# A change to a kernel

A Trainium2 kernel in raw Bass. Each change is traced through the code before it is run; then its result is given, and at the end why.

## The kernel

This version passes the check below. Parts that the changes do not touch are left out, as marked.

~~~python
from contextlib import ExitStack, contextmanager
import concourse.bass as bass
from concourse import mybir
F32 = mybir.dt.float32
F32R = mybir.dt.float32r
ALU = mybir.AluOpType
ACT = mybir.ActivationFunctionType
AX = mybir.AxisListType
P = 128
D = 512
KT = D // P
T = 4096
NB = 512
S = 3202
ST = -(-S // P)
SPAD = ST * P
LN_EPS = 1e-5
def f32(ap):
    return ap.bitcast(F32)
@contextmanager
def phase(nc, name):
    with ExitStack() as ctx:
        sems = []
        def sb(n, shape, dt):
            return ctx.enter_context(nc.sbuf_tensor(f"{name}_{n}", shape, dt))
        def ps(n, shape):
            return ctx.enter_context(nc.psum_tensor(f"{name}_{n}", shape, F32))
        def sem(n):
            sems.append(nc.alloc_semaphore(f"{name}_{n}"))
            return sems[-1]
        yield ctx, sb, ps, sem
    nc.clear_and_free_semaphores(sems)
    nc.all_engine_barrier()
def split_weights(nc, sem, name, jobs):
    PIECE = 2048
    pieces = []
    for src, hi, lo in jobs:
# ... lines 38 to 41 left out
        stage = inner.enter_context(nc.sbuf_tensor(f"{name}_stage", [P, 2, PIECE], F32))
        loaded = [sem(f"w_loaded{i}") for i in range(2)]
        hi_done, lo_done = sem("w_hi_done"), sem("w_lo_done")
        block = inner.enter_context(nc.Block())
        @block.sync
        def _(sp):
            for i, (src, _, _, w) in enumerate(pieces):
                if i >= 2:
                    sp.wait_ge(lo_done, i - 1)
                sp.dma_start(stage[:, i % 2, 0:w], src).then_inc(loaded[i % 2], 16)
        @block.scalar
        def _(act):
            for i, (_, hi, _, w) in enumerate(pieces):
                act.wait_ge(loaded[i % 2], 16 * (i // 2 + 1))
                act.activation(hi, stage[:, i % 2, 0:w], ACT.Copy).then_inc(hi_done, 1)
        @block.vector
        def _(dve):
            for i, (_, hi, lo, w) in enumerate(pieces):
                dve.wait_ge(loaded[i % 2], 16 * (i // 2 + 1))
                dve.wait_ge(hi_done, i + 1)
                dve.tensor_tensor(lo, stage[:, i % 2, 0:w], f32(hi), ALU.subtract).then_inc(lo_done, 1)
def rows(w, width):
    return [w[k * P:(k + 1) * P, 0:width] for k in range(w.shape[0] // P)]
def weight(nc, ctx, name, kt, width):
    hi = ctx.enter_context(nc.sbuf_tensor(f"{name}_hi", [P, kt, width], F32R))
    lo = ctx.enter_context(nc.sbuf_tensor(f"{name}_lo", [P, kt, width], F32R))
    return hi, lo
def weight_jobs(w, dram):
    return [(src, w[0][:, k, :], w[1][:, k, :]) for k, src in enumerate(rows(dram, dram.shape[1]))]
def project(nc, name, x, tokens, weights, outs, ln=None, places=None):
    RING = 4
    full, rest = divmod(tokens, NB)
    rest_pad = -(-rest // P) * P
    BLOCKS = full + (rest > 0)
    LOOPS = (full - 1) // 2
    def products(width):
        found = []
        for src, wname, kind, dst in outs:
            if kind == "heads":
                found += [(src, wname, kind, dst, t) for t in range(width // P)]
            else:
                found += [(src, wname, kind, dst, m) for m in range(weights[wname].shape[1] // P)]
        return found
# ... lines 85 to 101 left out
        split_weights(nc, sem, name, [j for n, w in weights.items() for j in weight_jobs(W[n], w)])
# ... lines 103 to 108 left out
            std, rstd = sb("std", [P, NB], F32), sb("rstd", [P, NB], F32)
            gb = sb("gb", [P, 2, KT], F32)
            eps = sb("eps", [P, 1], F32)
            inv_d, inv_dr = sb("inv_d", [P, P], F32), sb("inv_dr", [P, P], F32R)
            mean, var = ps("mean", [P, NB]), ps("var", [P, NB])
        out = [sb(f"out{i}", [P, 1024], F32R) for i in range(RING)]
        prod = [ps(f"prod{i}", [P, NB]) for i in range(RING)]
        x_loaded = [sem(f"x_loaded{i}") for i in range(2)]
        const_loaded, consts_done = sem("const_loaded"), sem("consts_done")
# ... lines 118 to 143 left out
        block = ctx.enter_context(nc.Block())
# ... lines 145 to 198 left out
            def deviation(n, j):
                w = width(n)[0]
                act.wait_ge(stats_done, n * 2 + 2)
                act.activation(std[:, 0:w], var[:, 0:w], ACT.Sqrt, bias=eps[:, 0:1]).then_inc(act_steps, 1)
# ... lines 203 to 239 left out
            def centre(n, j):
                w = width(n)[0]
                dve.wait_ge(stats_done, n * 2 + 1)
                step(n, XC, dve.tensor_tensor(xc[:, :, 0:w], xt[j][:, :, 0:w],
                                              mean[:, 0:w].unsqueeze(1).to_broadcast([P, KT, w]), ALU.subtract), False)
# ... lines 245 to 322 left out
class Layout:
    def __init__(self, hd):
        self.hd = hd
# ... lines 326 to 347 left out
        tiles = [[t for i in b for _, t in self.slots[i] if not isinstance(t, tuple)] for b in self.batches]
# ... lines 349 to 358 left out
    def chunk(self, c):
        half, at = (1 - c % 2, c // 2) if self.HALVES == 2 else (0, c)
# ... lines 361 to 364 left out
    def __init__(self, pair, k, qb, j, half, starts=False, next_k=None, next2_k=None, first=False, last=False,
                 final_head=False, last_two=False):
        self.final_head, self.last_two = final_head, last_two
        self.pair, self.k, self.qb, self.j = pair, k, qb, j
# ... lines 369 to 379 left out
def attention(nc, name, H, hd, q, k, v, row, acc_out, sums_out):
    SCALE = float(hd) ** -0.5
    L = Layout(hd)
    ROWS, HALVES, C, ROW = L.ROWS, L.HALVES, L.C, L.data
    SIDE, SUMS, NBATCH = L.SIDE, L.SUMS, L.NBATCH
    APART = SUMS == 1
# ... lines 386 to 389 left out
    with phase(nc, name) as (ctx, sb, ps, sem):
# ... lines 391 to 398 left out
        if APART:
            ones = sb("ones", [P, 1], F32)
            added, total = sb("added", [P, 2, NB], F32), sb("total", [P, NB], F32)
        score = [ps(f"score{i}", [P, NB]) for i in range(3)]
        mscore = [ps(f"mscore{i}", [P, NB]) for i in range(UNIT_BANKS)]
        acc = ps("acc", [P, NB])
# ... lines 405 to 417 left out
        def items(eng):
            def pair(p, first, last):
# ... lines 420 to 444 left out
        for i in range(2):
            FILLS.append((vt[i][:], 0.0))
            for half in range(HALVES):
                at = half * ROWS + ROW // 32 * 32
# ... lines 449 to 459 left out
        block = ctx.enter_context(nc.Block())
        @block.sync
        def _(sp):
            def load_kv(h, kk):
                rows = bass.ds(h * hd, hd)
                for half in range(HALVES):
                    for i, part in enumerate((0, 1, 0)):
                        at = half * ROWS + i * hd
# ... lines 468 to 471 left out
            def load_q(tile, n, loaded):
                for half in range(HALVES):
                    for i, part in enumerate((0, 0, 1)):
                        at = half * ROWS + i * hd
                        sp.dma_start(f32(tile[at:at + hd, :]),
                                     q_items[bass.ds(n, 1), part].rearrange("o r c -> (o r) c")).then_inc(loaded, 16)
            def move_row(n, j, use):
# ... lines 479 to 481 left out
                for half in range(HALVES):
                    at = half * ROWS + ROW
                    sp.dma_start(f32(qt[j][at:at + 1, :]), row[j:j + 1, :]).then_inc(row_loaded[j], 16)
            def store(h, qb, j, n):
# ... lines 486 to 490 left out
                for i in range(SUMS):
                    at = 3 * 32 if APART else i * 32 + hd
# ... lines 493 to 523 left out
        def _(pool):
            for it in items(pool) if APART else ():
                base = it.n * ADDS
                for i in range(1, 8):
                    pool.wait_ge(exp_done, it.n * ST + 3 * i + 3)
                    if i == 1:
                        if not it.first:
                            pool.wait_ge(add_done, base)
                        pool.tensor_tensor(added[:], prob[:, 1:3], prob[:, 4:6], ALU.add).then_inc(add_done, 1)
                    else:
                        pool.wait_ge(add_done, base + i - 1)
                        pool.tensor_tensor(added[:], added[:], prob[:, 3 * i + 1:3 * i + 3],
                                           ALU.add).then_inc(add_done, 1)
                pool.wait_ge(exp_done, it.n * ST + ST)
                pool.wait_ge(add_done, base + 7)
                pool.tensor_tensor(added[:, 0], added[:, 0], prob[:, 24], ALU.add).then_inc(add_done, 1)
                pool.tensor_tensor(added[0:LAST_KEYS, 1], added[0:LAST_KEYS, 1], prob[0:LAST_KEYS, 25],
                                   ALU.add).then_inc(add_done, 1)
                pool.wait_ge(add_done, base + 9)
                if not it.first:
                    pool.wait_ge(pv_done, it.n * NBATCH)
                pool.tensor_tensor(total[:], added[:, 0], added[:, 1], ALU.add).then_inc(add_done, 1)
        @block.scalar
        def _(act):
            def copy_acc(n, j, use):
                act.wait_ge(pv_done, n * NBATCH + NBATCH)
                act.wait_ge(acc_stored[j], use * STORED)
                act.activation(acc_sb[j][0:ACC_ROWS, :], acc[0:ACC_ROWS, :], ACT.Copy).then_inc(acc_copied, 1)
            def exp(it, t):
                act.wait_ge(score_done, it.n * ST + t + 1)
                if t in L.opens and not it.first:
                    b = L.opens[t]
                    act.wait_ge(pv_done, it.n * NBATCH - NBATCH + b + 1)
                    if APART:
                        last = max(L.batches[b][-1], 1)
                        act.wait_ge(add_done, it.n * ADDS - ADDS + (last if b < NBATCH - 1 else ADDS))
                act.activation(prob[:, t], score[SCORES[it.j][t]][:], ACT.Exp, scale=SCALE).then_inc(exp_done, 1)
            for it in items(act):
                for s in range(GROUPS):
                    if s == L.copy_at and not it.first:
                        copy_acc(it.n - 1, 1 - it.j, it.prev_use)
                    exp(it, 2 * s)
                    exp(it, 2 * s + 1)
                if it.last:
                    copy_acc(it.n, it.j, it.use)
        @block.vector
        def _(dve):
            def maximum(n, j, use, u):
# ... lines 572 to 574 left out
                dve.tensor_reduce(maxes[j][:, t, c:c + 1], mscore[u % UNIT_BANKS][:, 0:wide], AX.X,
                                  ALU.max).then_inc(unit_read, 1)
                if u == UNITS - 1:
# ... lines 578 to 580 left out
                    dve.tensor_reduce(negmax[j][:], maxes[j][:], AX.X, ALU.max, negate=True).then_inc(neg_done, 1)
# ... lines 582 to 591 left out
            for u in range(L.early):
                maximum(1, 1, 0, u)
            for it in items(dve):
# ... lines 595 to 600 left out
        @block.tensor
        def _(pe):
            def unit(n, j, kk, u):
# ... lines 604 to 606 left out
                half, at, wide = L.chunk(c)
                r = half * ROWS
                pe.matmul(mscore[u % UNIT_BANKS][:, 0:wide], qm[j][r:r + ROW, t:NB:NB // P],
                          kt[kk][r:r + ROW, at:at + wide], start=True, stop=True).then_inc(unit_done, 1)
# ... lines 611 to 618 left out
            def weigh(n, kk, b):
# ... lines 620 to 622 left out
                for i in L.batches[b]:
                    for c, what in L.slots[i]:
                        after = [x for later in L.slots[i + 1:] for x, _ in later if x == c]
                        if isinstance(what, tuple):
                            if what[0] == "sum":
                                pe.wait_ge(add_done, n * ADDS + ADDS)
                            mm = pe.matmul(acc[c * 32:c * 32 + 1, :], ones[:],
                                           total[:] if what[0] == "sum" else prob[:, what[1]],
                                           start=(i == 0), stop=not after)
                            continue
                        half, at = L.key_tile(what)
                        mm = pe.matmul(acc[c * 32:c * 32 + 32, :], vt[kk][:, half * (ST // HALVES) + at, :],
                                       prob[:, what], start=(i == 0), stop=not after)
                mm.then_inc(pv_done, 1)
# ... lines 637 to 641 left out
            for u in range(L.early):
                unit(1, 1, 0, u)
            def due(it, t):
                for ahead, u in units_of(it, t):
# ... lines 646 to 648 left out
                    if u == 0:
                        pe.wait_ge(qm_loaded[it.j], (it.use + 2) * LOADS)
                        if it.opens_next:
                            pe.wait_ge(k_loaded[it.next2_k], (it.pair + it.k + 1) * LOADS)
                    unit(it.n + 2, it.j, it.next2_k, u)
            for it in items(pe):
                for s in range(GROUPS):
# ... lines 656 to 662 left out
                    if s in L.at:
                        b, last = L.at[s]
                        if last and not it.first:
                            weigh(it.n - 1, it.prev_k, b)
                        elif not last:
                            if b == 0 and it.starts_head:
                                pe.wait_ge(v_loaded[it.k], (it.pair + 1) * 16)
                            weigh(it.n, it.k, b)
                if it.last:
                    for b, last in L.at.values():
                        if last:
                            weigh(it.n, it.k, b)
def blocks_of(eng):
    B = T // NB
# ... lines 677 to 681 left out
TERMS = ((0, 0), (0, 1), (1, 0))
def feature_tiles(ap, n):
    return ap.rearrange("(k p) t -> p k t", p=P)[:, :, bass.ds(n * NB, NB)]
def output_projection(nc, name, acc, sums, recips, x, wo, bo, out):
    KO = wo.shape[0] // P
    H = sums.shape[1]
    hd = wo.shape[0] // H
    HT = P // hd
    SIDE, SUMS = acc.shape[0], sums.shape[0]
    LOAD = 16 * (SIDE + H)
    spread = [t.rearrange("h (c t) -> (h c) t", c=P // H) for t in [sums[i] for i in range(SUMS)] + [recips]]
    with phase(nc, name) as (ctx, sb, ps, sem):
        WO = weight(nc, ctx, f"{name}_wo", KO, D)
        split_weights(nc, sem, name, weight_jobs(WO, wo))
        biaso = sb("biaso", [P, KT], F32)
        part = [sb(f"part{i}", [P, SIDE + 1, KO, NB], F32) for i in range(2)]
        total = sb("total", [P, SUMS, H * T // P], F32)
        oh = [sb(f"oh{i}", [P, KO, NB], F32R) for i in range(2)]
        ol = [sb(f"ol{i}", [P, KO, NB], F32R) for i in range(2)]
        xin = [sb(f"xin{i}", [P, KT, NB], F32) for i in range(2)]
        xout = [sb(f"xout{i}", [P, KT, NB], F32) for i in range(2)]
        prod = [[ps(f"prod{i}{m}", [P, NB]) for m in range(KT)] for i in range(2)]
        const_loaded, sums_loaded = sem("const_loaded"), sem("sums_loaded")
        total_done, recip_done, recips_stored = sem("total_done"), sem("recip_done"), sem("recips_stored")
        acc_loaded = [sem(f"acc_loaded{i}") for i in range(2)]
        x_loaded = [sem(f"x_loaded{i}") for i in range(2)]
        stored = [sem(f"stored{i}") for i in range(2)]
        sum_done, o_done, hi_done, lo_done = sem("sum_done"), sem("o_done"), sem("hi_done"), sem("lo_done")
        prod_done, added = sem("prod_done"), [sem(f"added{i}") for i in range(2)]
        block = ctx.enter_context(nc.Block())
        @block.sync
        def _(sp):
            if bo is not None:
                sp.dma_start(biaso[:], bo[:, :]).then_inc(const_loaded, 16)
            def load_acc(n, j):
                for i in range(SIDE):
                    sp.dma_start(part[j][:, i], feature_tiles(acc[i], n)).then_inc(acc_loaded[j], 16)
            def load_recips(n, j):
                for h in range(H):
                    at = h % HT * hd
                    sp.dma_start(part[j][at:at + hd, SIDE, h // HT, :],
                                 recips[h:h + 1, bass.ds(n * NB, NB)].broadcast_to([hd, NB])).then_inc(acc_loaded[j], 16)
            def load_x(n, j):
                sp.dma_start(xin[j][:], feature_tiles(x, n)).then_inc(x_loaded[j], 16)
            for i in range(SUMS):
                sp.dma_start(total[:, i], spread[i]).then_inc(sums_loaded, 16)
            for j in range(2):
                load_acc(j, j)
                load_x(j, j)
            sp.wait_ge(recip_done, 1)
            sp.dma_start(spread[SUMS], total[:, 0]).then_inc(recips_stored, 16)
            sp.wait_ge(recips_stored, 16)
            for j in range(2):
                load_recips(j, j)
            for n, j, i, more, two in blocks_of(sp):
                if two:
                    sp.wait_ge(lo_done, n + 1)
                    load_acc(n + 2, j)
                    load_recips(n + 2, j)
# ... lines 741 to 743 left out
                sp.dma_start(feature_tiles(out, n), xout[j][:]).then_inc(stored[j], 16)
            for j in range(2):
                sp.wait_ge(stored[j], T // NB // 2 * 16)
        @block.vector
        def _(dve):
            def normalise(n, j, i):
                dve.wait_ge(acc_loaded[j], i * LOAD + LOAD)
                for s in range(1, SIDE):
                    dve.tensor_tensor(part[j][:, 0], part[j][:, 0], part[j][:, s], ALU.add).then_inc(sum_done, 1)
                    dve.wait_ge(sum_done, n * (SIDE - 1) + s)
                dve.tensor_tensor(part[j][:, 0], part[j][:, 0], part[j][:, SIDE], ALU.mult).then_inc(o_done, 1)
            def split(n, j):
                dve.wait_ge(hi_done, n + 1)
                dve.tensor_tensor(ol[j][:], part[j][:, 0], f32(oh[j][:]), ALU.subtract).then_inc(lo_done, 1)
            def add(n, j, i):
# ... lines 759 to 761 left out
                for m in range(KT):
                    if bo is not None:
                        dve.scalar_tensor_tensor(xout[j][:, m], prod[j][m][:], biaso[:, m:m + 1], xin[j][:, m],
                                                 ALU.add, ALU.add).then_inc(added[j], 1)
                    else:
                        dve.tensor_tensor(xout[j][:, m], prod[j][m][:], xin[j][:, m], ALU.add).then_inc(added[j], 1)
            if bo is not None:
                dve.wait_ge(const_loaded, 16)
            dve.wait_ge(sums_loaded, 16 * SUMS)
            for i in range(1, SUMS):
                dve.tensor_tensor(total[:, 0], total[:, 0], total[:, i], ALU.add).then_inc(total_done, 1)
                dve.wait_ge(total_done, i)
            dve.reciprocal(total[:, 0], total[:, 0]).then_inc(recip_done, 1)
            normalise(0, 0, 0)
            split(0, 0)
            for n, j, i, more, _ in blocks_of(dve):
                if more:
                    normalise(n + 1, 1 - j, i + j)
                    split(n + 1, 1 - j)
                add(n, j, i)
        @block.scalar
        def _(act):
            def split(n, j):
                act.wait_ge(o_done, n + 1)
                act.activation(oh[j][:], part[j][:, 0], ACT.Copy).then_inc(hi_done, 1)
            split(0, 0)
            for n, j, _, more, _ in blocks_of(act):
                if more:
                    act.wait_ge(prod_done, n)
                    split(n + 1, 1 - j)
        @block.tensor
        def _(pe):
            for n, j, i, _, _ in blocks_of(pe):
                pe.wait_ge(lo_done, n + 1)
                pe.wait_ge(added[j], i * KT)
                for d in range(KT):
                    for t, (k, a, c) in enumerate([(k, a, c) for k in range(KO) for a, c in TERMS]):
                        mm = pe.matmul(prod[j][d][:], WO[a][:, k, d * P:(d + 1) * P], (oh, ol)[c][j][:, k],
                                       start=(t == 0), stop=(t == 3 * KO - 1))
                mm.then_inc(prod_done, 1)
def feed_forward(nc, name, x, w1, b1, func, w2, b2, out):
    F = w1.shape[1]
    FT = F // P
    HALF = FT // 2
    with phase(nc, name) as (ctx, sb, ps, sem):
        W1, W2 = weight(nc, ctx, f"{name}_w1", KT, F), weight(nc, ctx, f"{name}_w2", FT, D)
        split_weights(nc, sem, name, weight_jobs(W1, w1) + weight_jobs(W2, w2))
        bias1, bias2 = sb("bias1", [P, FT], F32), sb("bias2", [P, KT], F32)
        X = [sb(f"X{i}", [P, KT, NB], F32) for i in range(2)]
        xh = [sb(f"xh{i}", [P, KT, NB], F32R) for i in range(2)]
        xl = [sb(f"xl{i}", [P, KT, NB], F32R) for i in range(2)]
        y = sb("y", [P, KT, NB], F32)
        h = [sb(f"h{i}", [P, NB], F32) for i in range(2)]
        hh = [sb(f"hh{i}", [P, NB], F32R) for i in range(2)]
        hl = [sb(f"hl{i}", [P, NB], F32R) for i in range(2)]
        hp = [ps(f"hp{i}", [P, NB]) for i in range(2)]
        yp = [ps(f"yp{m}", [P, NB]) for m in range(KT)]
        const_loaded = sem("const_loaded")
        x_loaded = [sem(f"x_loaded{i}") for i in range(2)]
        xh_done, xl_done = sem("xh_done"), sem("xl_done")
        hp_done = [sem(f"hp_done{i}") for i in range(2)]
        h_done = [sem(f"h_done{i}") for i in range(2)]
        hh_done = [sem(f"hh_done{i}") for i in range(2)]
        hl_done = [sem(f"hl_done{i}") for i in range(2)]
        used = [sem(f"used{i}") for i in range(2)]
        y_done, stored = sem("y_done"), sem("stored")
        block = ctx.enter_context(nc.Block())
        def hidden(n, j, more):
            return [(n, j, m) for m in range(1, FT)] + ([(n + 1, 1 - j, 0)] if more else [])
# ... lines 831 to 835 left out
        @block.sync
        def _(sp):
            sp.dma_start(bias1[:], b1[:, :]).then_inc(const_loaded, 16)
            sp.dma_start(bias2[:], b2[:, :]).then_inc(const_loaded, 16)
            for j in range(2):
                sp.dma_start(X[j][:], feature_tiles(x, j)).then_inc(x_loaded[j], 16)
            for n, j, _, _, two in blocks_of(sp):
                sp.wait_ge(y_done, (n + 1) * KT)
                if two:
                    sp.dma_start(X[j][:], feature_tiles(x, n + 2)).then_inc(x_loaded[j], 16)
                sp.dma_start(feature_tiles(out, n), y[:]).then_inc(stored, 16)
            sp.wait_ge(stored, T // NB * 16)
        @block.scalar
        def _(act):
            def split(j, i, k):
                if k == 0:
                    act.wait_ge(x_loaded[j], i * 16 + 16)
                act.activation(xh[j][:, k], X[j][:, k], ACT.Copy).then_inc(xh_done, 1)
            def tile(n, m):
                b, before = uses(n, m)
                act.wait_ge(hp_done[b], before + 1)
                act.wait_ge(hl_done[b], before)
                act.activation(h[b][:], hp[b][:], func, bias=bias1[:, m:m + 1]).then_inc(h_done[b], 1)
                act.wait_ge(h_done[b], before + 1)
                act.wait_ge(used[b], before)
                act.activation(hh[b][:], h[b][:], ACT.Copy).then_inc(hh_done[b], 1)
            act.wait_ge(const_loaded, 32)
            for k in range(KT):
                split(0, 0, k)
            tile(0, 0)
            for n, j, i, more, _ in blocks_of(act):
                for nn, _, m in hidden(n, j, more):
                    for k in SPLIT_AT.get(m, ()) if more else ():
                        split(1 - j, i + j, k)
                    tile(nn, m)
        @block.vector
        def _(dve):
            def split(n, j, k):
                dve.wait_ge(xh_done, n * KT + k + 1)
                dve.tensor_tensor(xl[j][:, k], X[j][:, k], f32(xh[j][:, k]), ALU.subtract).then_inc(xl_done, 1)
            def tile(n, m):
                b, before = uses(n, m)
                dve.wait_ge(hh_done[b], before + 1)
                dve.tensor_tensor(hl[b][:], h[b][:], f32(hh[b][:]), ALU.subtract).then_inc(hl_done[b], 1)
            dve.wait_ge(const_loaded, 32)
            for k in range(KT):
                split(0, 0, k)
            tile(0, 0)
            for n, j, _, more, _ in blocks_of(dve):
                for nn, _, m in hidden(n, j, more):
                    for k in SPLIT_AT.get(m, ()) if more else ():
                        split(n + 1, 1 - j, k)
                    tile(nn, m)
                dve.wait_ge(used[(FT - 1) % 2], n * HALF + HALF)
                dve.wait_ge(stored, n * 16)
                for m in range(KT):
                    dve.scalar_tensor_tensor(y[:, m], yp[m][:], bias2[:, m:m + 1], X[j][:, m],
                                             ALU.add, ALU.add).then_inc(y_done, 1)
        @block.tensor
        def _(pe):
            def hidden_tile(n, j, m):
                b, before = uses(n, m)
                if m == 0:
                    pe.wait_ge(xl_done, (n + 1) * KT)
                pe.wait_ge(h_done[b], before)
                for t, (k, a, c) in enumerate([(k, a, c) for k in range(KT) for a, c in TERMS]):
                    mm = pe.matmul(hp[b][:], W1[a][:, k, m * P:(m + 1) * P], (xh, xl)[c][j][:, k],
                                   start=(t == 0), stop=(t == 3 * KT - 1))
                mm.then_inc(hp_done[b], 1)
            def use_hidden(n, m):
                b, before = uses(n, m)
                pe.wait_ge(hl_done[b], before + 1)
                if m == 0:
                    pe.wait_ge(y_done, n * KT)
                for a, c in TERMS:
                    for d in range(KT):
                        mm = pe.matmul(yp[d][:], W2[a][:, m, d * P:(d + 1) * P], (hh, hl)[c][b][:],
                                       start=(m == 0 and (a, c) == (0, 0)), stop=(m == FT - 1 and (a, c) == (1, 0)))
                mm.then_inc(used[b], 1)
            hidden_tile(0, 0, 0)
            for n, j, _, more, _ in blocks_of(pe):
                for nn, jj, m in hidden(n, j, more):
                    hidden_tile(nn, jj, m)
# ... lines 919 to 924 stand in the diff
        return nc.dram_tensor(n, shape, F32).ap()
    q, k, v, acc, sums, recips = [], [], [], [], [], []
    for i, (H, hd) in enumerate((L0, L1)):
        q.append(scratch(f"q{i}", [H, QB, 2, hd, NB]))
        k.append(scratch(f"k{i}", [2, H * hd, SPAD]))
        v.append(scratch(f"v{i}", [H, P, ST, hd]))
# ... lines 931 to 937 stand in the diff
            {"k0": a["L0_xattn_W_k"], "v0": a["L0_xattn_W_v"], "k1": a["L1_xattn_Wkv"][:, 0:D], "v1": a["L1_xattn_Wkv"][:, D:2 * D]},
            [("raw", "k0", "rows", k[0]), ("raw", "v0", "heads", v[0]),
             ("ln", "k1", "rows", k[1]), ("ln", "v1", "heads", v[1])],
            ln=(a["L1_xattn_ln_kv_g"], a["L1_xattn_ln_kv_b"]),
# ... lines 942 to 955 stand in the diff
    import numpy as np
    import concourse.bacc as bacc
    from concourse.bass_utils import run_bass_kernel_spmd
    nc = bacc.Bacc("TRN2", target_bir_lowering=False, num_devices=1)
    arrays, aps = {}, {}
    for name, value in inputs.items():
        a = np.asarray(value)
        if name in ("x", "ctx_1024"):
            a = a[0]
        if a.ndim == 1:
            a = a.reshape(-1, P)
        if name in TRANSPOSED or value.ndim == 1:
            a = a.T
        a = np.ascontiguousarray(a)
        arrays[f"in_{name}"] = a
        aps[name] = nc.dram_tensor(f"in_{name}", a.shape, mybir.dt.from_np(a.dtype), kind="ExternalInput").ap()
    out = nc.dram_tensor("out_t", (D, T), F32, kind="ExternalOutput").ap()
    build(nc, aps, out)
    r = run_bass_kernel_spmd(nc, [arrays], core_ids=[0])
    return np.ascontiguousarray(r.results[0]["out_t"].T)[None]
~~~

## The check

Each version is built for the chip and then run in the instruction-level simulator with its race detector on. The run must end, and the outputs must be finite and agree with the reference within bounds. A version can fail by a data race, a semaphore race, a deadlock, NaN or inf, wrong values, a read of memory that it has not written, or a refusal by the build. The simulator fills memory that was never written with NaN and refuses most reads of bytes that still belong to an earlier tile.

## Change 1, to the kernel above

~~~diff
--- before.py
+++ after.py
@@ -919,6 +919,361 @@
                     use_hidden(n, m - 1 if m else FT - 1)
                 if not more:
                     use_hidden(n, FT - 1)
+def middle(nc, name, acc, sums, recips, x, wo, w1, b1, w2, b2, gamma, beta, wq, x1, q):
+    H, BLOCKS, HT = sums.shape[1], T // NB, KT
+    hd = P // H
+    SIDE = acc.shape[0]
+    QH, QD = q.shape[0], q.shape[3]
+    HEADS = P // QD
+    spread = [t.rearrange("h (c t) -> (h c) t", c=P // H) for t in [sums[i] for i in range(SIDE)] + [recips]]
+    with phase(nc, name) as (ctx, sb, ps, sem):
+        WO, W1, W2 = weight(nc, ctx, f"{name}_wo", 1, D), weight(nc, ctx, f"{name}_w1", KT, D), weight(
+            nc, ctx, f"{name}_w2", HT, D)
+        WQ = weight(nc, ctx, f"{name}_wq", KT, D)
+        bias1, bias2, gb = sb("bias1", [P, HT], F32), sb("bias2", [P, KT], F32), sb("gb", [P, 2, KT], F32)
+        biasq, eps, inv_d = sb("biasq", [P, KT], F32), sb("eps", [P, 1], F32), sb("inv_d", [P, P], F32)
+        total = sb("total", [P, SIDE, H * T // P], F32)
+        part = sb("part", [P, SIDE + 1, NB], F32)
+        oh, ol = sb("oh", [P, NB], F32R), sb("ol", [P, NB], F32R)
+        xin, X = sb("xin", [P, KT, NB], F32), sb("X", [P, KT, NB], F32)
+        xh, xl = sb("xh", [P, KT, NB], F32R), sb("xl", [P, KT, NB], F32R)
+        h = [sb(f"h{i}", [P, NB], F32) for i in range(2)]
+        hh, hl = sb("hh", [P, HT, NB], F32R), sb("hl", [P, HT, NB], F32R)
+        y, yc, sq = sb("y", [P, KT, NB], F32), sb("yc", [P, KT, NB], F32), sb("sq", [P, KT, NB], F32)
+        ych, ycl = sb("ych", [P, KT, NB], F32R), sb("ycl", [P, KT, NB], F32R)
+        pair, ysum, sqsum = sb("pair", [P, 2, NB], F32), sb("ysum", [P, NB], F32), sb("sqsum", [P, NB], F32)
+        std, rstd = sb("std", [P, NB], F32), sb("rstd", [P, NB], F32)
+        scaled = [sb(f"scaled{i}", [P, NB], F32) for i in range(2)]
+        qout = sb("qout", [P, KT, 2, NB], F32R)
+        prod = [ps(f"prod{i}", [P, NB]) for i in range(KT)]
+        mean, var = ps("mean", [P, NB]), ps("var", [P, NB])
+        early = [f32(qout[:, i:i + 2]).rearrange("p a b c -> p (a b) c") for i in (0, 2)]
+        staged = {"wo": (std[:].unsqueeze(1), WO), "w1": (y[:], W1), "w2": (early[0], W2)}
+        gained_wq = early[1]
+        sums_loaded, const_loaded = sem("sums_loaded"), sem("const_loaded")
+        w_loaded = {n: sem(f"{n}_loaded") for n in ("wo", "w1", "w2", "wq")}
+        w_hi, w_lo = sem("w_hi"), sem("w_lo")
+        consts_done, total_done, recip_done, recips_stored = (
+            sem("consts_done"), sem("total_done"), sem("recip_done"), sem("recips_stored"))
+        gained, biasq_made, biasq_done = sem("gained"), sem("biasq_made"), sem("biasq_done")
+        acc_loaded, xin_loaded = sem("acc_loaded"), sem("xin_loaded")
+        sum_done, o_done, oh_done, ol_done = sem("sum_done"), sem("o_done"), sem("oh_done"), sem("ol_done")
+        a_done, x_done, xh_done, xl_done = sem("a_done"), sem("x_done"), sem("xh_done"), sem("xl_done")
+        hid_done, h_done, hh_done, hl_done = sem("hid_done"), sem("h_done"), sem("hh_done"), sem("hl_done")
+        c_done, y_done, y_stored = sem("c_done"), sem("y_done"), sem("y_stored")
+        pair_done, ysum_done, mean_done, yc_done = sem("pair_done"), sem("ysum_done"), sem("mean_done"), sem("yc_done")
+        sq_done, sqsum_done, var_done = sem("sq_done"), sem("sqsum_done"), sem("var_done")
+        std_done, rstd_done = sem("std_done"), sem("rstd_done")
+        ych_done, ycl_done, e_done = sem("ych_done"), sem("ycl_done"), sem("e_done")
+        scaled_done, qh_done, ql_done = sem("scaled_done"), sem("qh_done"), sem("ql_done")
+        q_stored = [sem(f"q_stored{i}") for i in range(KT)]
+        LOAD = 16 * (SIDE + H)
+        W_ORDER = ["wo", "w1", "w2", "wq"]
+        block = ctx.enter_context(nc.Block())
+        @block.sync
+        def _(sp):
+            def load_acc(n):
+                for i in range(SIDE):
+                    sp.dma_start(part[:, i], acc[i, :, n * NB:(n + 1) * NB]).then_inc(acc_loaded, 16)
+            def load_recips(n):
+                for i in range(H):
+                    sp.dma_start(part[i * hd:(i + 1) * hd, SIDE],
+                                 recips[i:i + 1, n * NB:(n + 1) * NB].broadcast_to([hd, NB])).then_inc(acc_loaded, 16)
+            def load_xin(n):
+                sp.dma_start(xin[:], feature_tiles(x, n)).then_inc(xin_loaded, 16)
+            def load_weight(n, to, dram):
+                sp.dma_start(to, dram.rearrange("(k p) c -> p k c", p=P)).then_inc(w_loaded[n], 16)
+            for i in range(SIDE):
+                sp.dma_start(total[:, i], spread[i]).then_inc(sums_loaded, 16)
+            load_weight("wo", staged["wo"][0], wo)
+            load_acc(0)
+            load_weight("w1", staged["w1"][0], w1)
+            for to, dram in ((bias1[:], b1), (bias2[:], b2), (gb[:, 0, :], gamma), (gb[:, 1, :], beta)):
+                sp.dma_start(to, dram[:, :]).then_inc(const_loaded, 16)
+            sp.wait_ge(recip_done, 1)
+            sp.dma_start(spread[SIDE], total[:, 0]).then_inc(recips_stored, 16)
+            load_xin(0)
+            sp.wait_ge(recips_stored, 16)
+            load_recips(0)
+            load_weight("w2", staged["w2"][0], w2)
+            load_weight("wq", sq[:], wq)
+            for n in range(-1, BLOCKS + 1):
+                if 0 <= n + 2 < BLOCKS:
+                    sp.wait_ge(ol_done, n + 2)
+                    load_acc(n + 2)
+                    load_recips(n + 2)
+                    sp.wait_ge(x_done, (n + 2) * KT)
+                    load_xin(n + 2)
+                if 0 <= n < BLOCKS:
+                    sp.wait_ge(y_done, (n + 1) * KT)
+                    sp.dma_start(feature_tiles(x1, n), y[:]).then_inc(y_stored, 16)
+                if 0 <= n - 1:
+                    for d in range(KT):
+                        sp.wait_ge(ql_done, (n - 1) * KT + d + 1)
+                        for g in range(HEADS):
+                            at = slice(g * QD, (g + 1) * QD)
+                            sp.dma_start(q[d * HEADS + g, n - 1].rearrange("s r c -> r s c"),
+                                         f32(qout[at, d])).then_inc(q_stored[d], 16)
+            sp.wait_ge(y_stored, 16 * BLOCKS)
+            for d in range(KT):
+                sp.wait_ge(q_stored[d], 16 * HEADS * BLOCKS)
+        @block.scalar
+        def _(act):
+            def split_weight(n):
+                stage, (hi, _) = staged[n]
+                act.wait_ge(w_loaded[n], 16)
+                act.activation(hi[:], stage, ACT.Copy).then_inc(w_hi, 1)
+            def split_o(n):
+                act.wait_ge(o_done, n + 1)
+                act.wait_ge(a_done, n * KT)
+                act.activation(oh[:], part[:, 0], ACT.Copy).then_inc(oh_done, 1)
+            def split_x(n):
+                act.wait_ge(hid_done, n * HT)
+                for k in range(KT):
+                    act.wait_ge(x_done, n * KT + k + 1)
+                    act.activation(xh[:, k], X[:, k], ACT.Copy).then_inc(xh_done, 1)
+            def hidden(n, m):
+                act.wait_ge(hid_done, n * HT + m + 1)
+                act.wait_ge(hl_done, n * HT + m - 1 if n * HT + m > 1 else 0)
+                act.activation(h[m % 2][:], prod[m][:], ACT.Relu, bias=bias1[:, m:m + 1]).then_inc(h_done, 1)
+                act.wait_ge(h_done, n * HT + m + 1)
+                act.wait_ge(c_done, n * KT)
+                act.activation(hh[:, m], h[m % 2][:], ACT.Copy).then_inc(hh_done, 1)
+            def square(n):
+                act.wait_ge(yc_done, n + 1)
+                act.wait_ge(sqsum_done, n)
+                act.activation(sq[:], yc[:], ACT.Square).then_inc(sq_done, 1)
+            def split_yc(n):
+                act.wait_ge(yc_done, n + 1)
+                act.wait_ge(e_done, n * KT)
+                act.activation(ych[:], yc[:], ACT.Copy).then_inc(ych_done, 1)
+            def deviation(n):
+                act.wait_ge(var_done, n + 1)
+                act.wait_ge(rstd_done, n)
+                act.activation(std[:], var[:], ACT.Sqrt, bias=eps[:, 0:1]).then_inc(std_done, 1)
+            def split_q(n, d):
+                act.wait_ge(scaled_done, n * KT + d + 1)
+                act.wait_ge(q_stored[d], n * 16 * HEADS)
+                act.activation(qout[:, d, 0], scaled[d % 2][:], ACT.Identity, bias=biasq[:, d:d + 1]).then_inc(qh_done, 1)
+            act.wait_ge(consts_done, 2)
+            split_weight("wo")
+            split_weight("w1")
+            split_o(0)
+            split_weight("w2")
+            split_x(0)
+            act.wait_ge(gained, KT)
+            act.activation(WQ[0][:], gained_wq, ACT.Copy).then_inc(w_hi, 1)
+            act.wait_ge(biasq_made, 1)
+            act.activation(biasq[:], var[:, 0:KT], ACT.Copy).then_inc(biasq_done, 1)
+            act.wait_ge(const_loaded, 16 * 4)
+            act.wait_ge(w_lo, len(W_ORDER))
+            act.wait_ge(biasq_done, 1)
+            for n in range(BLOCKS + 1):
+                if n > 0:
+                    square(n - 1)
+                for m in range(HT) if n < BLOCKS else ():
+                    hidden(n, m)
+                    if m == 1 and n > 0:
+                        split_yc(n - 1)
+                if n == BLOCKS:
+                    split_yc(n - 1)
+                if n > 0:
+                    deviation(n - 1)
+                if n + 1 < BLOCKS:
+                    split_o(n + 1)
+                    split_x(n + 1)
+                for d in range(KT) if n > 0 else ():
+                    split_q(n - 1, d)
+        @block.vector
+        def _(dve):
+            def split_weight(i, n):
+                stage, (hi, lo) = staged[n]
+                dve.wait_ge(w_hi, i + 1)
+                dve.tensor_tensor(lo[:], stage, f32(hi[:]), ALU.subtract).then_inc(w_lo, 1)
+            def normalise(n):
+                dve.wait_ge(acc_loaded, (n + 1) * LOAD)
+                for s in range(1, SIDE):
+                    dve.tensor_tensor(part[:, 0], part[:, 0], part[:, s], ALU.add).then_inc(sum_done, 1)
+                    dve.wait_ge(sum_done, n * (SIDE - 1) + s)
+                dve.tensor_tensor(part[:, 0], part[:, 0], part[:, SIDE], ALU.mult).then_inc(o_done, 1)
+            def split_o(n):
+                dve.wait_ge(oh_done, n + 1)
+                dve.tensor_tensor(ol[:], part[:, 0], f32(oh[:]), ALU.subtract).then_inc(ol_done, 1)
+            def add_x(n):
+                dve.wait_ge(xin_loaded, 16 * (n + 1))
+                for d in range(KT):
+                    dve.wait_ge(a_done, n * KT + d + 1)
+                    dve.tensor_tensor(X[:, d], prod[d][:], xin[:, d], ALU.add).then_inc(x_done, 1)
+            def split_x(n):
+                dve.wait_ge(xh_done, (n + 1) * KT)
+                dve.tensor_tensor(xl[:], X[:], f32(xh[:]), ALU.subtract).then_inc(xl_done, 1)
+            def split_hidden(n, m):
+                dve.wait_ge(hh_done, n * HT + m + 1)
+                dve.tensor_tensor(hl[:, m], h[m % 2][:], f32(hh[:, m]), ALU.subtract).then_inc(hl_done, 1)
+            def finish(n, d):
+                if d == 0:
+                    dve.wait_ge(y_stored, 16 * n)
+                dve.wait_ge(c_done, n * KT + d + 1)
+                dve.scalar_tensor_tensor(y[:, d], prod[d][:], bias2[:, d:d + 1], X[:, d],
+                                         ALU.add, ALU.add).then_inc(y_done, 1)
+            def presum(src, to, i, before, done):
+                dve.tensor_tensor(pair[:], src[:, 0:2], src[:, 2:4], ALU.add).then_inc(pair_done, 1)
+                dve.wait_ge(pair_done, i + 1)
+                dve.wait_ge(*before)
+                dve.tensor_tensor(to[:], pair[:, 0], pair[:, 1], ALU.add).then_inc(done, 1)
+            def sum_y(n):
+                dve.wait_ge(y_done, (n + 1) * KT)
+                presum(y, ysum, 2 * n, (mean_done, n), ysum_done)
+            def sum_squares(n):
+                dve.wait_ge(sq_done, n + 1)
+                presum(sq, sqsum, 2 * n + 1, (var_done, n), sqsum_done)
+            def centre(n):
+                dve.wait_ge(mean_done, n + 1)
+                dve.tensor_tensor(yc[:], y[:], mean[:].unsqueeze(1).to_broadcast([P, KT, NB]),
+                                  ALU.subtract).then_inc(yc_done, 1)
+            def split_yc(n):
+                dve.wait_ge(ych_done, n + 1)
+                dve.tensor_tensor(ycl[:], yc[:], f32(ych[:]), ALU.subtract).then_inc(ycl_done, 1)
+            def invert(n):
+                dve.wait_ge(std_done, n + 1)
+                dve.reciprocal(rstd[:], std[:]).then_inc(rstd_done, 1)
+            def scale(n, d):
+                dve.wait_ge(e_done, n * KT + d + 1)
+                dve.wait_ge(ql_done, max(n * KT + d - 1, 0))
+                dve.tensor_tensor(scaled[d % 2][:], prod[d][:], rstd[:], ALU.mult).then_inc(scaled_done, 1)
+            def split_q(n, d):
+                dve.wait_ge(qh_done, n * KT + d + 1)
+                dve.scalar_tensor_tensor(qout[:, d, 1], scaled[d % 2][:], biasq[:, d:d + 1], f32(qout[:, d, 0]),
+                                         ALU.add, ALU.subtract).then_inc(ql_done, 1)
+            dve.memset(eps[:], LN_EPS).then_inc(consts_done, 1)
+            dve.memset(inv_d[:], 1.0 / D).then_inc(consts_done, 1)
+            dve.wait_ge(sums_loaded, 16 * SIDE)
+            for i in range(1, SIDE):
+                dve.tensor_tensor(total[:, 0], total[:, 0], total[:, i], ALU.add).then_inc(total_done, 1)
+                dve.wait_ge(total_done, i)
+            dve.reciprocal(total[:, 0], total[:, 0]).then_inc(recip_done, 1)
+            split_weight(0, "wo")
+            split_weight(1, "w1")
+            normalise(0)
+            split_o(0)
+            split_weight(2, "w2")
+            add_x(0)
+            split_x(0)
+            dve.wait_ge(w_loaded["wq"], 16)
+            dve.wait_ge(const_loaded, 16 * 4)
+            for k in range(KT):
+                dve.tensor_scalar(gained_wq[:, k], sq[:, k], gb[:, 0, k:k + 1], None, ALU.mult).then_inc(gained, 1)
+            dve.wait_ge(w_hi, 4)
+            dve.tensor_tensor(WQ[1][:], gained_wq, f32(WQ[0][:]), ALU.subtract).then_inc(w_lo, 1)
+            dve.wait_ge(biasq_done, 1)
+            for n in range(BLOCKS + 1):
+                if n > 0:
+                    centre(n - 1)
+                for m in range(HT) if n < BLOCKS else ():
+                    split_hidden(n, m)
+                    if m == 2 and n > 0:
+                        sum_squares(n - 1)
+                if n == BLOCKS:
+                    sum_squares(n - 1)
+                if n > 0:
+                    split_yc(n - 1)
+                if n + 1 < BLOCKS:
+                    normalise(n + 1)
+                if n > 0:
+                    invert(n - 1)
+                if n + 1 < BLOCKS:
+                    split_o(n + 1)
+                for d in range(KT) if n < BLOCKS else ():
+                    finish(n, d)
+                if n + 1 < BLOCKS:
+                    add_x(n + 1)
+                if n < BLOCKS:
+                    sum_y(n)
+                if n > 0:
+                    dve.wait_ge(rstd_done, n)
+                    scale(n - 1, 0)
+                if n + 1 < BLOCKS:
+                    split_x(n + 1)
+                for d in range(KT) if n > 0 else ():
+                    if d + 1 < KT:
+                        scale(n - 1, d + 1)
+                    split_q(n - 1, d)
+        @block.tensor
+        def _(pe):
+            def products(to, w, d, parts, tiles, ready=None):
+                for t, (k, a, c) in enumerate([(k, a, c) for k in range(tiles) for a, c in TERMS]):
+                    if ready and t % 3 == 0:
+                        ready(k)
+                    mm = pe.matmul(to[:], w[a][:, k, d * P:(d + 1) * P], parts[c](k), start=(t == 0),
+                                   stop=(t == 3 * tiles - 1))
+                return mm
+            def attended(n):
+                pe.wait_ge(ol_done, n + 1)
+                if n > 0:
+                    pe.wait_ge(y_done, n * KT)
+                for d in range(KT):
+                    products(prod[d], WO, d, (lambda k: oh[:], lambda k: ol[:]), 1).then_inc(a_done, 1)
+            def hidden(n):
+                pe.wait_ge(xl_done, n + 1)
+                if n == 0:
+                    pe.wait_ge(w_lo, 2)
+                for m in range(HT):
+                    if n > 1:
+                        pe.wait_ge(scaled_done, (n - 2) * KT + m + 1)
+                    products(prod[m], W1, m, (lambda k: xh[:, k], lambda k: xl[:, k]), KT).then_inc(hid_done, 1)
+            def project(n):
+                if n == 0:
+                    pe.wait_ge(w_lo, 3)
+                for d in range(KT):
+                    products(prod[d], W2, d, (lambda k: hh[:, k], lambda k: hl[:, k]), HT,
+                             (lambda k: pe.wait_ge(hl_done, n * HT + k + 1)) if d == 0 else None).then_inc(c_done, 1)
+            def average(to, src):
+                return pe.matmul(to[:], inv_d[:], src[:], start=True, stop=True)
+            def queries(n):
+                pe.wait_ge(ycl_done, n + 1)
+                if n == 0:
+                    pe.wait_ge(w_lo, 4)
+                for d in range(KT):
+                    if n + 2 < BLOCKS:
+                        pe.wait_ge(x_done, (n + 2) * KT + d + 1)
+                    elif d == 0:
+                        pe.wait_ge(y_done, BLOCKS * KT)
+                    if n == BLOCKS - 1:
+                        pe.wait_ge(scaled_done, n * KT)
+                    products(prod[d], WQ, d, (lambda k: ych[:, k], lambda k: ycl[:, k]), KT).then_inc(e_done, 1)
+            pe.wait_ge(consts_done, 2)
+            pe.wait_ge(w_lo, 1)
+            attended(0)
+            pe.wait_ge(w_loaded["wq"], 16)
+            pe.wait_ge(const_loaded, 16 * 4)
+            for d in range(KT):
+                for k in range(KT):
+                    mm = pe.matmul(var[:, d:d + 1], sq[:, k, d * P:(d + 1) * P], gb[:, 1, k:k + 1], start=(k == 0),
+                                   stop=(k == KT - 1))
+            mm.then_inc(biasq_made, 1)
+            for n in range(BLOCKS + 1):
+                if n < BLOCKS:
+                    if n == 0:
+                        pe.wait_ge(x_done, KT)
+                    hidden(n)
+                if n > 0:
+                    pe.wait_ge(sqsum_done, n)
+                    if n > 1:
+                        pe.wait_ge(std_done, n - 1)
+                    else:
+                        pe.wait_ge(biasq_done, 1)
+                    average(var, sqsum).then_inc(var_done, 1)
+                if n < BLOCKS:
+                    project(n)
+                if n + 1 < BLOCKS:
+                    attended(n + 1)
+                if n > 0:
+                    queries(n - 1)
+                if n < BLOCKS:
+                    pe.wait_ge(ysum_done, n + 1)
+                    if n > 0:
+                        pe.wait_ge(yc_done, n)
+                    average(mean, ysum).then_inc(mean_done, 1)
 def build(nc, a, out):
     L0, L1 = (8, 16), (16, 32)
     def scratch(n, shape):
@@ -931,7 +1286,7 @@
         acc.append(scratch(f"acc{i}", [Layout(hd).SIDE, H * hd, T]))
         sums.append(scratch(f"sums{i}", [Layout(hd).SUMS, H, T]))
         recips.append(scratch(f"recips{i}", [H, T]))
-    x1, mid = scratch("x1", [D, T]), [scratch(f"mid{i}", [D, T]) for i in range(2)]
+    x1, mid = scratch("x1", [D, T]), scratch("mid", [D, T])
     row = scratch("row", [2, NB])
     ctx_t, x = a["ctx_1024"], a["x"]
     project(nc, "kv", ctx_t, S,
@@ -942,14 +1297,11 @@
             places={"pe": (0.15, 0.55), "dve": (0.2, 0.4, 0.6, 0.9), "act": (0.2, 0.6, 0.9)})
     project(nc, "pq0", x, T, {"q0": a["L0_xattn_W_q"]}, [("raw", "q0", "items", q[0])])
     attention(nc, "a0", *L0, q[0], k[0], v[0], row, acc[0], sums[0])
-    output_projection(nc, "o0", acc[0], sums[0], recips[0], x, a["L0_xattn_W_o"], None, mid[0])
-    feed_forward(nc, "f0", mid[0], a["L0_xattn_w1"], a["L0_xattn_b1"], ACT.Relu, a["L0_xattn_w2"], a["L0_xattn_b2"], x1)
-    project(nc, "pq1", x1, T, {"q1": a["L1_xattn_Wq"]}, [("ln", "q1", "items", q[1])],
-            ln=(a["L1_xattn_ln_q_g"], a["L1_xattn_ln_q_b"]),
-            places={"pe": (0.25, 1), "dve": (0, 0.25, 0.5, 0.5), "act": (0.25, 0.25, 1)})
+    middle(nc, "m", acc[0], sums[0], recips[0], x, a["L0_xattn_W_o"], a["L0_xattn_w1"], a["L0_xattn_b1"],
+           a["L0_xattn_w2"], a["L0_xattn_b2"], a["L1_xattn_ln_q_g"], a["L1_xattn_ln_q_b"], a["L1_xattn_Wq"], x1, q[1])
     attention(nc, "a1", *L1, q[1], k[1], v[1], row, acc[1], sums[1])
-    output_projection(nc, "o1", acc[1], sums[1], recips[1], x1, a["L1_xattn_Wo"], a["L1_xattn_bo"], mid[1])
-    feed_forward(nc, "f1", mid[1], a["L1_xattn_W1"], a["L1_xattn_b1"], ACT.Silu, a["L1_xattn_W2"], a["L1_xattn_b2"], out)
+    output_projection(nc, "o1", acc[1], sums[1], recips[1], x1, a["L1_xattn_Wo"], a["L1_xattn_bo"], mid)
+    feed_forward(nc, "f1", mid, a["L1_xattn_W1"], a["L1_xattn_b1"], ACT.Silu, a["L1_xattn_W2"], a["L1_xattn_b2"], out)
 TRANSPOSED = {"x", "ctx_1024", "L0_xattn_w1", "L0_xattn_w2", "L1_xattn_Wq", "L1_xattn_Wkv", "L1_xattn_Wo",
               "L1_xattn_W1", "L1_xattn_W2"}
 def kernel(**inputs):
~~~

### Trace

1. Hunks in order.
- A new `middle` phase replaces o0, f0 and pq1. It adds its own SBUF tiles, 6 PSUM tensors (`prod` x4, `mean`, `var`) and about 51 semaphores.
- `mid` becomes one DRAM scratch.
- The call list runs `middle(... x1, q[1])`, and o1/f1 go through `mid`.

2. Space and shapes, taking four partial sums (SIDE is defined in unseen lines).
- The weights take 4096+3*16384 = 53248 B. The small constants take about 600, `total` 4096, `part` 10240 and `oh/ol` 4096.
- `xin/X` and `xh/xl` take 32768, `h` 4096, `hh/hl` 16384, `y/yc/sq` 24576 and `ych/ycl` 16384. `pair/ysum/sqsum` take 8192, `std/rstd` 4096, `scaled` 4096 and `qout` 16384.
- The sum is about 199250 B against about 212,800. PSUM uses 6 banks of 8, and 51 semaphores is under the 256 on the core, of which some are reserved.
- `spread` indexes `sums[i]` up to SIDE, so it needs SUMS >= SIDE for hd=16. The Layout lines are left out. The non-APART store `i * 32 + hd` gives one sum row per column group, which is consistent with that.
- The hidden width must be 512 for `HT = KT`; the input shape is not printed.

3. Staging aliases. Is any staged weight overwritten too soon?
- `wo` sits in `std`, which `deviation(0)` rewrites. ACT has passed `act.wait_ge(w_lo, len(W_ORDER))` by then.
- `w1` sits in `y`. `finish(0)` runs on DVE after DVE's own split, and that split waited `w_hi` 2.
- `w2` and the gained wq sit in the two halves of `qout`. ACT writes `qout` only after w_lo 4, and DVE writes it behind `qh_done`.
- Raw wq sits in `sq`. `square(0)` comes after `gained` 4 (DVE's reads) and `biasq_made` (PE's reads). The aliases hold.

4. Startup order.
- SP issues sums, wo, acc, w1 and constants, then waits `recip_done`, stores, waits 16, and loads recips, w2 and wq.
- DVE reaches the reciprocal needing only `sums_loaded`. It then takes w_hi 1 and 2, and `normalise(0)` with acc_loaded 192 = 16*(4+8).
- ACT goes wo, w1, `split_o(0)`, w2, `split_x(0)`. DVE goes split_o, w2, `add_x(0)`, `split_x(0)`. PE's `attended(0)` needs w_lo 1 and ol_done 1. No cycle appears.
- For biasq, four accumulation groups share the `var` bank, one column each. Each runs k=0..3 to its end before the next `start`. The Trainium skill's PSUM page says first_mm clears bits over the bank but keeps the data, so the finished columns survive.

5. `prod` banks, the most reused memory. PE order per trip is hidden(n), var(n-1), project(n), attended(n+1), queries(n-1), mean(n).
- hidden(n) after attended(n): `xl_done` n+1 follows xh and x_done 4(n+1). For hidden(n) after queries(n-2), it waits `scaled_done (n-2)*4+m+1`; at n=2, m=0 that is 1. At n=1 no query has run.
- project(n), d=0, writes bank 0 after hl_done 4n+1, hence after ACT read `prod[0]`. Banks 1 to 3 are written after hl_done 4n+4.
- attended(n+1) waits `y_done` 4(n+1), after all `finish(n)` reads.
- queries(n') waits `x_done` 4(n'+2)+d+1, i.e. add_x(n'+2, d). n'=5 uses 29..32. n'=6 and 7 use y_done 32, and n'=7 adds scaled_done 28. Each bank is free when rewritten.

6. `mean` and `var`.
- mean(n) waits ysum_done n+1 and yc_done n. var(n-1) waits sqsum_done n, then std_done n-1, or biasq_done in the first trip.
- Could ACT still be reading `var` for biasq? `biasq_done` closes that.

7. Could the steady state deadlock? Take n=1.
- DVE: centre(0) needs mean_done 1, issued at the end of PE trip 0. split_hidden 0..2 need ACT hidden(1,0..2). PE has issued all of hidden(1) before it waits for `sqsum_done` 1. sum_squares(0) needs square(0), first in ACT's trip.
- PE then runs var and project; DVE's invert gets std_done after ACT's hidden. split_o(2) feeds attended(2), which also needs y_done 8 from finish(1). add_x(2) follows.
- scale(0,0) needs e_done 1, from queries(0), whose x_done 9 comes from add_x(2), earlier on DVE. DVE's split_x(2) needs ACT split_x(2), which precedes ACT split_q(0). That is consistent.
- Last trip n=8: square(7), sum_squares(7), split_yc(7), var(7), queries(7), scale and split_q all complete without hidden work.

8. SP ordering.
- Trip -1 waits ol_done 1, loads acc 1, waits x_done 4 and loads xin 1. Trip 0 waits ol_done 2 and x_done 8, both made in DVE trip 0 before anything needs the y store (finish(0) waits y_stored 0).
- Trip 1 waits ol_done 3 and x_done 12. finish(1) needs y_stored 16, issued in trip 0. The q stores wait ql_done 1..4, made late in DVE trip 1.
- ACT split_q(1,d) needs q_stored 64, issued in SP trip 1. SP trips 7 and 8 drain q6 and q7.

9. Do completion counts mix?
- `acc_loaded` for the next block is issued only after the previous block's split_o, and hence after its full count was consumed. `xin_loaded` and `y_stored` are likewise one block at a time.
- `q_stored[d]` is awaited as multiples of 64, before the next group can be issued. `const_loaded` is awaited only at the full 64.

10. SBUF reuse.
- `h[m%2]` index i waits hl_done i-1, the reader of i-2. `hh` waits c_done 4n, which covers `hl` through hh_done. `xh` waits hid_done 4n, and `ych` waits e_done 4n.
- `scaled` at index i waits ql_done i-1, so split_q(i-2) is done.
- `yc` rewritten by centre(n): its ACT readers are covered by DVE's earlier waits on sq_done and ych_done. `pair` indices run 0,1,2,...,15, matching y0, sq0, y1, ..., sq7.
- `ysum` waits mean_done n and `sqsum` waits var_done n.
- `X` rewritten by add_x(n+1): DVE already waited xh_done for block n, and finish(n) ran first on the same engine. `part` reloads only after ol_done.

11. Same-engine reads after writes on DVE.
- part sums wait `sum_done`, pair waits `pair_done`, rstd waits `rstd_done n`, and sum_y waits `y_done`. split_q's `scaled` is covered through qh_done. ACT's `h` waits h_done.
- Each DVE instruction has at most one PSUM tensor input.

12. Arithmetic.
- inv_d = 1/512 on presummed 128-row data gives the mean and variance.
- q = rstd*((gamma*Wq)^T yc) + Wq^T beta, with lo = (scaled+biasq)-hi. This equals LN followed by the projection.
- The stored pair `qout[at, d]` is [32,2,512] and matches `q[head, n]` viewed "r s c", with four heads per 128 rows.

13. Weighing. No fault was found. The riskiest new access is queries(n) overwriting `prod` straight after attended(n+2), closed by `pe.wait_ge(x_done, (n + 2) * KT + d + 1)`. The residual doubt is in unseen shapes (SUMS, hidden width). The forecast is a pass.

Verdict before the run: it passes the check (chance of passing: 85 in 100).

### Result

The version passed the check. It also gave the right result on a Trainium2 chip.

## Why change 1 passed

A near version failed with a data race:

~~~text
RaceCondition: Single-core race (core 0)
WRITE(m_scaled0) without proper synchronization with prior op READ(m_scaled0) which is DVE instruction #2344, but this WRITE is only synchronized with DVE instructions through #2341.
[cut]
~~~

From that version to this one:

~~~diff
--- before.py
+++ after.py
@@ -1140,5 +1140,5 @@
             def scale(n, d):
                 dve.wait_ge(e_done, n * KT + d + 1)
-                dve.wait_ge(qh_done, max(n * KT + d - 1, 0))
+                dve.wait_ge(ql_done, max(n * KT + d - 1, 0))
                 dve.tensor_tensor(scaled[d % 2][:], prod[d][:], rstd[:], ALU.mult).then_inc(scaled_done, 1)
             def split_q(n, d):
~~~

The deciding place is the two-slot `scaled` ring. DVE issues `scale(n - 1, d + 1)` before `split_q(n - 1, d)`, so for d = 2 and 3 tile i = n*KT + d reuses the slot right behind `split_q` of tile i-2; for d = 0 and 1 other DVE work stands between. Two reads must finish first: ACT's copy into `qout[:, d, 0]` and DVE's own read of `scaled[d % 2]`.

`dve.wait_ge(ql_done, max(n * KT + d - 1, 0))` demands i-1 finished splits, tiles 0 to i-2. For i=2 that is 1; for i=4 it is 3. It covers ACT as well, since each split waits on `qh_done`.

The near version waited on `qh_done` with the same count, which shows only that ACT had finished. The message names exactly this: WRITE(m_scaled0) against a READ by DVE #2344, synchronised with DVE only through #2341. The read is likely `split_q` of the tile two earlier.

The rule comes from the message: issue order on DVE does not clear an earlier DVE read. The Trainium skill's VectorE page measures stale same-engine read-after-write but gives no such measurement for a write after a read, so harm from the near version on a chip is not run.

The `prod` banks hold too: `queries` waits `x_done`, or `y_done` and `scaled_done` at the end.

The trace in hindsight. The forecast was right. Step 10 decided it: "`scaled` at index i waits ql_done i-1, so split_q(i-2) is done", although step 13 ranked `prod` as riskier. Step 10 also closes `X` with "finish(n) ran first on the same engine"; that order is not enough by the near version's message. What closes it is `pe.wait_ge(y_done, n * KT)` in `attended`, followed by DVE's `a_done` wait. Step 3 makes the same slip for `w1` in `y` ("`finish(0)` runs on DVE after DVE's own split"); what orders that read before the write is PE's `pe.wait_ge(w_lo, 2)` in `hidden(0)`, followed by DVE's `c_done` wait in `finish`. Step 10 leaves DVE's own earlier reads of `pair` and `yc` unargued; `sqsum_done`, `mean_done` and `ycl_done` chains through PE and ACT cover them. The counts of 51 semaphores and about 199250 B recount correctly. Step 2 rested on left-out Layout lines and unprinted input shapes; the pass settles SUMS, the hidden width and the fit.

To carry over. When a fused phase reuses a small ring read by two engines, check that waits, direct or chained through other engines, or an explicit drain show both readers done before the overwrite, including a read issued earlier on the writing engine.
